# A change to a kernel

A Trainium2 kernel in Tile. Each change is traced through the code before it is run; then its result is given, and at the end why.

## The kernel

This version passes the check below. Lines that stand in the diff are not repeated here, as marked.

~~~python
import math
from contextlib import ExitStack
import concourse.bass as bass
import concourse.tile as tile
from concourse import mybir
from concourse.masks import make_identity
from concourse._compat import with_exitstack
F32 = mybir.dt.float32
I32 = mybir.dt.int32
AF = mybir.ActivationFunctionType
ALU = mybir.AluOpType
AX = mybir.AxisListType
PSUM = bass.MemoryType.PSUM
P = 128
D = 256
NH = 16
HD = 16
BLK = 16
FF = 704
HF = FF // 2
HC = [(0, 128), (128, 128), (256, 96)]
HP = 384
LN_EPS = 1e-5
EXP_BITS = 0x7F800000
MAGIC = 1.5 * 2.0**22
BELOW = 1.0 - 2.0**-21
def blocks(ap, n=BLK):
    return ap.rearrange("p (g e) -> p g e", e=n)
def over_blocks(ap, n=BLK):
    return ap.unsqueeze(2).to_broadcast([ap.shape[0], ap.shape[1], n])
@with_exitstack
def kernel_body(
    ctx: ExitStack,
    tc: tile.TileContext,
    x: bass.AP,
    a_wqT: bass.AP,
    a_wkT: bass.AP,
    a_wvT: bass.AP,
    a_wq: bass.AP,
    a_wk: bass.AP,
    a_bq: bass.AP,
    a_bk: bass.AP,
    a_bv: bass.AP,
    a_mapT: bass.AP,
    b_wqT: bass.AP,
    b_wkT: bass.AP,
    b_wvT: bass.AP,
    b_wwT: bass.AP,
    b_wrT: bass.AP,
    b_woT: bass.AP,
    b_bq: bass.AP,
    b_bk: bass.AP,
    b_bv: bass.AP,
    b_bw: bass.AP,
    b_br: bass.AP,
    b_bo: bass.AP,
    w_gate: bass.AP,
    w_up: bass.AP,
    w_down: bass.AP,
    out: bass.AP,
):
# ... lines 62 to 74 stand in the diff
    def ps_mm(name):
# ... lines 76 to 91 stand in the diff
    def load_wT(dst, src):
        nc.scalar.dma_start(dst, src.rearrange("(c p) n -> p c n", p=P))
    def load_row(dst, src):
        nc.scalar.dma_start(dst, src.unsqueeze(0).to_broadcast([P, src.shape[0]]))
    wgT = one([P, KC, FF], "wgT")
    wuT = one([P, KC, FF], "wuT")
# ... lines 98 to 129 stand in the diff
    def transpose_group(dst, src, name):
        for c in range(KC):
            tp = ps_tp(f"{name}_{c}")
            for s in range(S):
                nc.tensor.transpose(
                    tp[:, s * P : (s + 1) * P], src[:, s, c * P : (c + 1) * P], ident
                )
            nc.scalar.copy(dst[:, c, :], tp)
    def quantize(pool, src, dst, p, n, name, wide=1024):
        g = n // BLK
        amax = pool.tile([P, wide // BLK], F32, tag="amax", name=f"amax_{name}")[:p, :g]
        sc = pool.tile([P, wide // BLK], F32, tag="sc", name=f"sc_{name}")[:p, :g]
        rs = pool.tile([P, wide // BLK], F32, tag="rs", name=f"rs_{name}")[:p, :g]
        a = pool.tile([P, wide], F32, tag="qa", name=f"qa_{name}")[:p, :n]
        m = pool.tile([P, wide], F32, tag="qm", name=f"qm_{name}")[:p, :n]
        nc.vector.tensor_reduce(
            amax, blocks(src), AX.X, ALU.max, apply_absolute_value=True
        )
        nc.vector.tensor_scalar(sc, amax, 1.0 / 6.0, 1e-12, ALU.mult, ALU.max)
        nc.vector.reciprocal(rs, sc)
        nc.vector.scalar_tensor_tensor(
            blocks(a), blocks(src), BELOW, over_blocks(rs), ALU.mult, ALU.mult
        )
        nc.vector.tensor_scalar(
            m.bitcast(I32), a.bitcast(I32), EXP_BITS, None, ALU.bitwise_and
        )
        nc.vector.tensor_scalar(m, m, 1.0, MAGIC, ALU.max, ALU.mult)
        nc.vector.tensor_add(a, a, m)
        nc.vector.tensor_sub(a, a, m)
        scb = over_blocks(sc)
        a = blocks(a)
        if len(dst.shape) == 4:
            a = a.rearrange("p (h g) e -> p h g e", h=dst.shape[1])
            scb = scb.rearrange("p (h g) e -> p h g e", h=dst.shape[1])
        nc.gpsimd.tensor_mul(dst, a, scb)
    def prepare_ffn(pool):
        R = FF // 8
        for w, wT, name in ((w_gate, wgT, "g"), (w_up, wuT, "u")):
            for i in range(4):
                raw = pool.tile([P, FF], F32, tag="wraw", name=f"w{name}{i}")[:R, : 2 * D]
                nc.gpsimd.dma_start(
                    raw.rearrange("p (t k) -> p t k", t=2),
# ... lines 172 to 178 stand in the diff
                        nc.tensor.transpose(
                            tp[:, (2 * c + t) * R : (2 * c + t + 1) * R],
                            wq[:, t * D + c * P : t * D + (c + 1) * P],
                            ident[:R, :R],
                        )
                nc.scalar.copy(
                    wT[:, :, 2 * R * i : 2 * R * (i + 1)],
                    tp[:, : 4 * R].rearrange("p (c n) -> p c n", c=2),
                )
        for i in range(2):
# ... lines 189 to 195 stand in the diff
                    nc.tensor.transpose(
                        tp[:n, c * P : (c + 1) * P],
                        wq[:, h * HF + at : h * HF + at + n],
                        ident,
                    )
                nc.scalar.copy(
                    wdT[:, 3 * h : 3 * h + 2, i * P : (i + 1) * P],
                    tp[:, : 2 * P].rearrange("p (c n) -> p c n", c=2),
                )
                n = HC[2][1]
# ... lines 206 to 222 stand in the diff
            mapT = one([P, KC, P], "mapT", ap1)
            nc.gpsimd.memset(mapT, 0.0)
            for h in range(NH):
                o = (h % 8) * HD
# ... lines 227 to 232 stand in the diff
            load_row(grow[:, :D], a_bq)
            load_row(grow[:, D:], a_bk)
# ... lines 235 to 248 stand in the diff
                        nc.tensor.matmul(
                            gram[c][:, : D + 1 - c * P],
                            xn[:, s, c * P : (c + 1) * P],
# ... lines 252 to 259 stand in the diff
            g01 = one([P, P], "g01", ap1)
            nc.vector.tensor_scalar_mul(g01, gram[0][:, P:D], 2.0)
            g11 = one([P, P], "g11", ap1)
            nc.vector.tensor_copy(g11, gram[1][:, :P])
            sums = one([P, KC], "sums", ap1)
            nc.vector.tensor_scalar_mul(sums[:, 0:1], gram[0][:, D : D + 1], 2.0)
            nc.vector.tensor_scalar_mul(sums[:, 1:2], gram[1][:, P : P + 1], 2.0)
            prod = one([P, KC, 2 * D], "prod", ap1)
            for c in range(KC):
                mm = ps_mm(f"gw{c}")
                if c == 0:
                    nc.tensor.matmul(mm, g00, wqkA[:, 0, :], start=True, stop=True)
                else:
                    nc.tensor.matmul(mm, g01, wqkA[:, 0, :], start=True, stop=False)
                    nc.tensor.matmul(mm, g11, wqkA[:, 1, :], start=False, stop=True)
                nc.vector.scalar_tensor_tensor(
                    prod[:, c, :], grow, sums[:, c : c + 1], mm, ALU.mult, ALU.add
                )
            nc.vector.tensor_mul(prod, prod, wqkA)
            part = one([P, 2], "part", ap1)
            nc.vector.tensor_reduce(
                part, prod.rearrange("p c (t m) -> p t c m", t=2), AX.XY, ALU.add
            )
            tot = ps_mm("tot")
            nc.tensor.matmul(tot[:, 0:2], ones, part, start=True, stop=True)
            nc.vector.tensor_mul(grow, grow, grow)
            ssq = one([P, 2], "ssq", ap1)
            nc.vector.tensor_reduce(
# ... lines 288 to 301 stand in the diff
            )
            bmat = one([P, 4, P], "bmat", ap1)
            nc.vector.tensor_copy(bmat, bcol.unsqueeze(2).to_broadcast([P, 4, P]))
            def fold(dst, lhs):
                for t in range(2):
                    mm = ps_mm(f"fold{t}")
                    for c in range(KC):
                        nc.tensor.matmul(
                            mm[:, c * P : (c + 1) * P],
                            lhs(t, c),
                            mapT[:, c, :],
                            start=True,
                            stop=True,
                        )
                    if t == 0:
                        nc.vector.tensor_scalar_mul(dst, mm[:, :D], rn[:, 0:1])
                    else:
                        nc.vector.scalar_tensor_tensor(
                            dst, mm[:, :D], rn[:, 1:2], dst, ALU.mult, ALU.add
                        )
# ... lines 322 to 563 stand in the diff
    (_A + "Wq", (1, 0)),
    (_A + "Wk", (1, 0)),
    (_A + "Wv", (1, 0)),
    (_A + "Wq", (0, 1)),
    (_A + "Wk", (0, 1)),
    (_A + "bq", (0,)),
    (_A + "bk", (0,)),
    (_A + "bv", (0,)),
    (_A + "weights", (0, 2, 1)),
    (_B + "Wq_w", (1, 0)),
    (_B + "Wk_w", (1, 0)),
    (_B + "Wv_w", (1, 0)),
    (_B + "Ww_w", (1, 0)),
    (_B + "Wr_w", (1, 0)),
    (_B + "Wo_w", (1, 0)),
    (_B + "Wq_b", (0,)),
    (_B + "Wk_b", (0,)),
    (_B + "Wv_b", (0,)),
    (_B + "Ww_b", (0,)),
    (_B + "Wr_b", (0,)),
    (_B + "Wo_b", (0,)),
    (_F + "w_gate", (0, 1)),
    (_F + "w_up", (0, 1)),
    (_F + "w_down", (0, 1)),
]
def kernel(**inputs):
    import numpy as _np
    import concourse.bacc as _bacc
    import concourse.tile as _tile
    from concourse import mybir as _mybir
    from concourse.bass_utils import run_bass_kernel_spmd as _run
    nc = _bacc.Bacc("TRN2", target_bir_lowering=False, num_devices=1)
    arrays, args = {}, []
    for i, (name, axes) in enumerate(_INS):
        a = _np.ascontiguousarray(_np.transpose(_np.asarray(inputs[name]), axes))
        key = f"in_{i}_{name}_dram"
        arrays[key] = a
        args.append(
            nc.dram_tensor(key, a.shape, _mybir.dt.from_np(a.dtype), kind="ExternalInput").ap()
        )
    shape = _np.shape(inputs["L0_attn_a_x"])
    args.append(nc.dram_tensor("out_0_dram", shape, F32, kind="ExternalOutput").ap())
    with _tile.TileContext(nc) as tc:
        kernel_body(tc, *args)
    r = _run(nc, [arrays], core_ids=[0])
    return r.results[0]["out_0_dram"]
~~~

## The check

Each version is built for the chip and then run in the instruction-level simulator with its race detector on. The run must end, and the outputs must be finite and agree with the reference within bounds. A version can fail by a data race, a semaphore race, a deadlock, NaN or inf, wrong values, a read of memory that it has not written, or a refusal by the build. The simulator fills memory that was never written with NaN and refuses most reads of bytes that still belong to an earlier tile. Tile gives a tile its slot at its first write; tiles of one tag take their slots in the order in which the code first writes them, while other ready work may be reordered; a deadlock over slots is found when the kernel is built.

## Change 1, to the kernel above

~~~diff
--- before.py
+++ after.py
@@ -62,13 +62,13 @@
     nc = tc.nc
     S, NB, _ = x.shape
     NJ = NB // P
-    NT = NJ * S
     GT = S * P
-    CH = 4
     KC = D // P
+    NV = D + 2 * NH
     wp = ctx.enter_context(tc.tile_pool(name="w", bufs=1))
-    xp = ctx.enter_context(tc.tile_pool(name="x", bufs=1))
+    xp = ctx.enter_context(tc.tile_pool(name="x", bufs=8))
     small = ctx.enter_context(tc.tile_pool(name="small", bufs=4))
+    fp = ctx.enter_context(tc.tile_pool(name="f", bufs=2))
     ps = ctx.enter_context(tc.tile_pool(name="ps", bufs=2, space=PSUM))
     def one(shape, name, pool=wp, dtype=F32):
         return pool.tile(shape, dtype, tag=name, name=name)
@@ -76,16 +76,19 @@
         return ps.tile([P, 512], F32, tag="mm", name=name, bufs=4)
     def ps_tp(name):
         return ps.tile([P, 512], F32, tag="tp", name=name, bufs=2)
-    def ps_out(name):
-        return ps.tile([P, 512], F32, tag="o", name=name, bufs=2)
+    def ps_side(name):
+        return ps.tile([P, 512], F32, tag="side", name=name, bufs=2)
+    def group_tile(name):
+        return fp.tile([P, S, D], F32, tag="tok", name=name, bufs=4)
+    def turned_tile(name):
+        return fp.tile([P, KC, GT], F32, tag="turned", name=name, bufs=6)
     ident = one([P, P], "ident")
     make_identity(nc, ident)
-    nhalf = one([P, 4 * S], "nhalf")
+    nhalf = one([P, S], "nhalf")
     nc.gpsimd.memset(nhalf, -0.5)
-    xj = []
-    for j in range(NJ):
-        xj.append(one([P, S, D], f"x{j}", xp))
-    def load_x(j):
+    xj = {}
+    def load_x(j, name):
+        xj[j] = xp.tile([P, S, D], F32, tag="x", name=f"{name}{j}")
         nc.sync.dma_start(
             xj[j], x[:, j * P : (j + 1) * P, :].rearrange("s p d -> p s d")
         )
@@ -98,32 +101,45 @@
     wdT = one([P, 6, D], "wdT")
     wvz = one([P, KC, 2 * D], "wvz")
     bvz = one([P, 2 * D], "bvz")
-    stats = [one([P, CH * S, 2], f"stats{c}") for c in range(NJ // CH)]
-    rstds = [one([P, CH * S], f"rstd{c}") for c in range(NJ // CH)]
-    def take_stats(j, s):
-        bn = small.tile([P, 6], F32, tag="bn", name=f"bn_{j}_{s}")
-        nc.vector.bn_stats(bn, xj[j][:, s, :])
-        nc.vector.bn_aggr(stats[j // CH][:, (j % CH) * S + s, :], bn)
-    def take_rstd(c, lo, n):
-        v = small.tile([P, CH * S], F32, tag="vare", name=f"vare_{c}_{lo}")[:, :n]
-        t = small.tile([P, CH * S], F32, tag="newt", name=f"newt_{c}_{lo}")[:, :n]
-        y = rstds[c][:, lo : lo + n]
-        nc.gpsimd.tensor_scalar(
-            v, stats[c][:, lo : lo + n, 1], 1.0, LN_EPS, ALU.mult, ALU.add
-        )
-        nc.gpsimd.tensor_tensor(y, v, nhalf[:, :n], ALU.pow)
+    wqkB = one([P, KC, 2 * D], "wqkB")
+    wvgB = one([P, KC, NV], "wvgB")
+    woB = one([P, KC, D], "woB")
+    bqkB = one([P, 2 * D], "bqkB")
+    bvgB = one([P, NV], "bvgB")
+    boB = one([P, D], "boB")
+    lb = one([P, 1], "lb")
+    hqs = [one([P, 2, HP], f"hq{i}", fp) for i in range(3)]
+    for hq in hqs:
+        nc.gpsimd.memset(hq[:, :, HF:], 0.0)
+    norms = {}
+    def new_norm(key, pool=small, bufs=6):
+        kw = dict(bufs=bufs) if pool is small else {}
+        tag = "" if pool is small else f"{key[0]}{key[1]}"
+        mv = pool.tile([P, S, 2], F32, tag="mv" + tag, name=f"mv_{key[0]}{key[1]}", **kw)
+        rstd = pool.tile([P, S], F32, tag="rstd" + tag, name=f"rstd_{key[0]}{key[1]}", **kw)
+        norms[key] = mv, rstd
+    def take_stats(key, xs, s):
+        bn = small.tile([P, 6], F32, tag="bn", name=f"bn_{key[0]}{key[1]}_{s}")
+        nc.vector.bn_stats(bn, xs)
+        nc.vector.bn_aggr(norms[key][0][:, s, :], bn)
+    def take_rstd(key):
+        mv, y = norms[key]
+        v = small.tile([P, S], F32, tag="vare", name=f"vare_{key[0]}{key[1]}")
+        t = small.tile([P, S], F32, tag="newt", name=f"newt_{key[0]}{key[1]}")
+        nc.gpsimd.tensor_scalar(v, mv[:, :, 1], 1.0, LN_EPS, ALU.mult, ALU.add)
+        nc.gpsimd.tensor_tensor(y, v, nhalf, ALU.pow)
         nc.gpsimd.tensor_mul(t, y, y)
         nc.gpsimd.tensor_mul(t, t, v)
         nc.gpsimd.tensor_scalar(t, t, -0.5, 1.5, ALU.mult, ALU.add)
         nc.gpsimd.tensor_mul(y, y, t)
-    def normalize(dst, j):
+    def normalize(dst, key, j):
+        mv, rstd = norms[key]
         for s in range(S):
-            i = (j % CH) * S + s
             nc.vector.tensor_scalar(
                 dst[:, s, :],
                 xj[j][:, s, :],
-                stats[j // CH][:, i, 0:1],
-                rstds[j // CH][:, i : i + 1],
+                mv[:, s, 0:1],
+                rstd[:, s : s + 1],
                 ALU.subtract,
                 ALU.mult,
             )
@@ -172,7 +188,7 @@
                     w[2 * R * i : 2 * R * (i + 1), :].rearrange("(t p) k -> p t k", p=R),
                 )
                 wq = pool.tile([P, FF], F32, tag="wq", name=f"wq{name}{i}")[:R, : 2 * D]
-                quantize(pool, raw, blocks(wq), R, 2 * D, f"w{name}{i}", FF)
+                quantize(fp, raw, blocks(wq), R, 2 * D, f"w{name}{i}")
                 tp = ps_tp(f"tpw{name}{i}")
                 for c in range(KC):
                     for t in range(2):
@@ -189,7 +205,7 @@
             raw = pool.tile([P, FF], F32, tag="wraw", name=f"wd{i}")
             nc.gpsimd.dma_start(raw, w_down[i * P : (i + 1) * P, :])
             wq = pool.tile([P, FF], F32, tag="wq", name=f"wqd{i}")
-            quantize(pool, raw, blocks(wq), P, FF, f"wd{i}", FF)
+            quantize(fp, raw, blocks(wq), P, FF, f"wd{i}")
             for h in range(2):
                 tp = ps_tp(f"tpwd{i}{h}")
                 for c, (at, n) in enumerate(HC):
@@ -206,17 +222,17 @@
                 nc.scalar.copy(
                     wdT[:n, 3 * h + 2, i * P : (i + 1) * P], tp[:n, 2 * P : 3 * P]
                 )
-    def linear_attention_a():
-        with tc.tile_pool(name="a1", bufs=1) as ap1, tc.tile_pool(name="a2", bufs=2) as ap2:
+    def attention_a_sums():
+        with tc.tile_pool(name="a1", bufs=1) as ap1:
             wqkA = one([P, KC, 2 * D], "wqkA", ap1)
-            load_x(0)
-            load_wT(wqkA[:, :, :D], a_wqT)
-            load_wT(wqkA[:, :, D:], a_wkT)
+            for j in range(NJ):
+                load_x(j, "xa")
+                if j == 0:
+                    load_wT(wqkA[:, :, :D], a_wqT)
+                    load_wT(wqkA[:, :, D:], a_wkT)
             bcol = one([P, 4], "bcol", ap1)
             nc.scalar.dma_start(bcol[:, 0:2], a_bq.rearrange("(c p) -> p c", p=P))
             nc.scalar.dma_start(bcol[:, 2:4], a_bk.rearrange("(c p) -> p c", p=P))
-            for j in range(1, NJ):
-                load_x(j)
             wnat = one([P, 2, KC, D], "wnat", ap1)
             load_wT(wnat[:, 0], a_wq)
             load_wT(wnat[:, 1], a_wk)
@@ -227,6 +243,18 @@
                 nc.gpsimd.dma_start(mapT[o : o + HD, h // 8, o : o + HD], a_mapT[h])
             load_wT(wvz[:, :, :D], a_wvT)
             load_row(bvz[:, :D], a_bv)
+            load_wT(wqkB[:, :, :D], b_wqT)
+            load_wT(wqkB[:, :, D:], b_wkT)
+            load_wT(wvgB[:, :, :D], b_wvT)
+            load_wT(wvgB[:, :, D : D + NH], b_wwT)
+            load_wT(wvgB[:, :, D + NH :], b_wrT)
+            load_wT(woB, b_woT)
+            load_row(bqkB[:, :D], b_bq)
+            load_row(bqkB[:, D:], b_bk)
+            load_row(bvgB[:, :D], b_bv)
+            load_row(bvgB[:, D : D + NH], b_bw)
+            load_row(bvgB[:, D + NH :], b_br)
+            load_row(boB, b_bo)
             ones = one([P, P], "ones", ap1)
             nc.gpsimd.memset(ones, 1.0)
             grow = one([P, 2 * D], "grow", ap1)
@@ -235,14 +263,14 @@
             xna = [one([P, S, D + 1], f"xna{i}", ap1) for i in range(2)]
             for t in xna:
                 nc.gpsimd.memset(t[:, :, D:], 1.0)
-            gram = [ps_out(f"gram{c}") for c in range(KC)]
-            xnT = []
+            gram = [ps_side(f"gram{c}") for c in range(KC)]
             for j in range(NJ):
+                new_norm(("a", j), wp)
                 for s in range(S):
-                    take_stats(j, s)
-                take_rstd(j // CH, (j % CH) * S, S)
+                    take_stats(("a", j), xj[j][:, s, :], s)
+                take_rstd(("a", j))
                 xn = xna[j % 2]
-                normalize(xn[:, :, :D], j)
+                normalize(xn[:, :, :D], ("a", j), j)
                 for s in range(S):
                     edge = dict(start=(j + s == 0), stop=(j == NJ - 1 and s == S - 1))
                     for c in range(KC):
@@ -252,8 +280,6 @@
                             xn[:, s, c * P :],
                             **edge,
                         )
-                xnT.append(one([P, KC, GT], f"xnT{j}", ap1))
-                transpose_group(xnT[j], xn[:, :, :D], f"tpA{j}")
             prepare_ffn(ap1)
             g00 = one([P, P], "g00", ap1)
             nc.vector.tensor_copy(g00, gram[0][:, :P])
@@ -288,14 +314,13 @@
                 ssq, grow.rearrange("p (t m) -> p t m", t=2), AX.X, ALU.add
             )
             nc.vector.scalar_tensor_tensor(
-                ssq, ssq, float(NT * P), tot[:, 0:2], ALU.mult, ALU.add
+                ssq, ssq, float(NJ * S * P), tot[:, 0:2], ALU.mult, ALU.add
             )
             rn = one([P, 2], "rn", ap1)
             nc.scalar.activation(rn, ssq, AF.Sqrt)
             nc.vector.reciprocal(rn, rn)
             nc.vector.tensor_mul(ssq, ssq, rn)
             nc.vector.tensor_mul(ssq, ssq, rn)
-            lb = one([P, 1], "lb", ap1)
             nc.vector.tensor_reduce(lb, ssq, AX.X, ALU.add)
             nc.vector.tensor_scalar(
                 lb, lb, -0.5, -math.log(HD), ALU.mult, ALU.add
@@ -322,242 +347,251 @@
             for e in range(KC):
                 fold(wvz[:, e, D:], lambda t, c: wnat[:, t, c, e * P : (e + 1) * P])
             fold(bvz[:, D:], lambda t, c: bmat[:, 2 * t + c, :])
-            for j in range(NJ):
-                for h in range(S // 2):
-                    vz = ap2.tile([P, 2, 2 * D], F32, tag="vz", name=f"vz{j}_{h}")
-                    for i in range(2):
-                        s = 2 * h + i
-                        mm = ps_mm(f"vzp{j}_{s}")
-                        for c in range(KC):
-                            nc.tensor.matmul(
-                                mm,
-                                xnT[j][:, c, s * P : (s + 1) * P],
-                                wvz[:, c, :],
-                                start=(c == 0),
-                                stop=(c == KC - 1),
-                            )
-                        nc.vector.tensor_add(vz[:, i, :], mm, bvz)
-                    e = ap2.tile([P, 2, D], F32, tag="e", name=f"e{j}_{h}")
-                    nc.scalar.activation(e, vz[:, :, D:], AF.Exp, bias=lb)
-                    st = small.tile([P, 2 * NH], F32, tag="st", name=f"st{j}_{h}")
-                    nc.vector.tensor_reduce(
-                        st, e.rearrange("p i (n m) -> p (i n) m", m=HD), AX.X, ALU.add
+    def attention_a(j):
+        xnT = turned_tile(f"xnT{j}")
+        def begin():
+            load_x(j, "x")
+            xn = group_tile(f"xnA{j}")
+            normalize(xn, ("a", j), j)
+            transpose_group(xnT, xn, f"tpA{j}")
+            new_norm(("f1", j))
+        def half(h):
+            vz = fp.tile([P, 2, 2 * D], F32, tag="vz", name=f"vz{j}_{h}")
+            for i in range(2):
+                s = 2 * h + i
+                mm = ps_side(f"vzp{j}_{s}")
+                for c in range(KC):
+                    nc.tensor.matmul(
+                        mm,
+                        xnT[:, c, s * P : (s + 1) * P],
+                        wvz[:, c, :],
+                        start=(c == 0),
+                        stop=(c == KC - 1),
                     )
-                    rst = small.tile([P, 2 * NH], F32, tag="rst", name=f"rst{j}_{h}")
-                    nc.vector.reciprocal(rst, st)
-                    def by_head(ap):
-                        return ap.rearrange("p i (n m) -> p i n m", m=HD)
-                    def heads(ap):
-                        return over_blocks(ap).rearrange("p (i n) m -> p i n m", i=2)
-                    nc.gpsimd.tensor_mul(by_head(e), by_head(vz[:, :, :D]), heads(st))
-                    nc.gpsimd.tensor_mul(by_head(e), by_head(e), heads(rst))
-                    xs = xj[j][:, 2 * h : 2 * h + 2, :]
-                    nc.vector.tensor_add(xs, xs, e)
-                    for i in range(2):
-                        take_stats(j, 2 * h + i)
-    def ffn(k, last):
-        with tc.tile_pool(name=f"f{k}", bufs=2) as fp:
-            hqs = [one([P, 2, HP], f"hq{k}_{i}", fp) for i in range(3)]
-            for hq in hqs:
-                nc.gpsimd.memset(hq[:, :, HF:], 0.0)
-            xqT, hT = {}, {}
-            def project_in(j):
-                if j % CH == 0:
-                    take_rstd(j // CH, 0, CH * S)
-                xn = fp.tile([P, S, D], F32, tag="xn", name=f"xn{k}_{j}")
-                normalize(xn, j)
-                xq = fp.tile([P, S, D], F32, tag="xq", name=f"xq{k}_{j}")
-                quantize(
-                    fp,
-                    xn.rearrange("p s d -> p (s d)"),
-                    blocks(xq.rearrange("p s d -> p (s d)")),
-                    P,
-                    S * D,
-                    f"x{k}_{j}",
-                )
-                xqT[j] = fp.tile([P, KC, GT], F32, tag="xqT", name=f"xqT{k}_{j}")
-                transpose_group(xqT[j], xq, f"tpF{k}_{j}")
-            def hidden(t):
-                j, s = divmod(t, S)
-                h = fp.tile([P, FF], F32, tag="h", name=f"h{k}_{t}")
-                for half in range(2):
-                    cols = slice(half * HF, (half + 1) * HF)
-                    g = ps_mm(f"g{k}_{t}_{half}")
-                    u = ps_mm(f"u{k}_{t}_{half}")
-                    for c in range(KC):
-                        lhs = xqT[j][:, c, s * P : (s + 1) * P]
-                        edge = dict(start=(c == 0), stop=(c == KC - 1))
-                        nc.tensor.matmul(g[:, :HF], lhs, wgT[:, c, cols], **edge)
-                        nc.tensor.matmul(u[:, :HF], lhs, wuT[:, c, cols], **edge)
-                    sil = fp.tile([P, HF], F32, tag="sil", name=f"sil{k}_{t}_{half}")
-                    nc.scalar.activation(sil, g[:, :HF], AF.Silu)
-                    nc.vector.tensor_mul(h[:, cols], sil, u[:, :HF])
-                hq = hqs[t % 3]
-                quantize(
-                    fp,
-                    h,
-                    hq[:, :, :HF].rearrange("p h (g e) -> p h g e", e=BLK),
-                    P,
-                    FF,
-                    f"h{k}_{t}",
-                )
-            def project_out(t):
-                j, s = divmod(t, S)
-                hq = hqs[t % 3]
-                hqT = fp.tile([P, 6, P], F32, tag="hqT", name=f"hqT{k}_{t}")
-                for half in range(2):
-                    tp = ps_tp(f"tph{k}_{t}_{half}")
-                    for c in range(3):
-                        nc.tensor.transpose(
-                            tp[:, c * P : (c + 1) * P],
-                            hq[:, half, c * P : (c + 1) * P],
-                            ident,
-                        )
-                    nc.scalar.copy(
-                        hqT[:, 3 * half : 3 * half + 3, :],
-                        tp[:, :HP].rearrange("p (c n) -> p c n", c=3),
+                nc.vector.tensor_add(vz[:, i, :], mm, bvz)
+            e = fp.tile([P, 2, D], F32, tag="e", name=f"e{j}_{h}")
+            nc.scalar.activation(e, vz[:, :, D:], AF.Exp, bias=lb)
+            st = small.tile([P, 2 * NH], F32, tag="st", name=f"st{j}_{h}")
+            nc.vector.tensor_reduce(
+                st, e.rearrange("p i (n m) -> p (i n) m", m=HD), AX.X, ALU.add
+            )
+            rst = small.tile([P, 2 * NH], F32, tag="rst", name=f"rst{j}_{h}")
+            nc.vector.reciprocal(rst, st)
+            def by_head(ap):
+                return ap.rearrange("p i (n m) -> p i n m", m=HD)
+            def heads(ap):
+                return over_blocks(ap).rearrange("p (i n) m -> p i n m", i=2)
+            nc.gpsimd.tensor_mul(by_head(e), by_head(vz[:, :, :D]), heads(st))
+            nc.gpsimd.tensor_mul(by_head(e), by_head(e), heads(rst))
+            xs = xj[j][:, 2 * h : 2 * h + 2, :]
+            nc.vector.tensor_add(xs, xs, e)
+            for i in range(2):
+                take_stats(("f1", j), xj[j][:, 2 * h + i, :], 2 * h + i)
+        return [begin, lambda: half(0), lambda: half(1)]
+    xqT = {}
+    def ffn_in(k, j):
+        key = (f"f{k}", j)
+        def begin():
+            take_rstd(key)
+            xn = group_tile(f"xn{k}_{j}")
+            normalize(xn, key, j)
+            xq = group_tile(f"xq{k}_{j}")
+            quantize(
+                fp,
+                xn.rearrange("p s d -> p (s d)"),
+                blocks(xq.rearrange("p s d -> p (s d)")),
+                P,
+                S * D,
+                f"x{k}_{j}",
+            )
+            xqT[key] = turned_tile(f"xqT{k}_{j}")
+            transpose_group(xqT[key], xq, f"tpF{k}_{j}")
+            if k == 1:
+                new_norm(("b", j))
+        return [begin]
+    n_hidden = [0]
+    def ffn(k, j, s):
+        key = (f"f{k}", j)
+        tag = f"{k}_{j}_{s}"
+        hq = hqs[n_hidden[0] % 3]
+        n_hidden[0] += 1
+        h = fp.tile([P, FF], F32, tag="h", name=f"h{tag}")
+        for half in range(2):
+            cols = slice(half * HF, (half + 1) * HF)
+            g = ps_mm(f"g{tag}_{half}")
+            u = ps_mm(f"u{tag}_{half}")
+            for c in range(KC):
+                lhs = xqT[key][:, c, s * P : (s + 1) * P]
+                edge = dict(start=(c == 0), stop=(c == KC - 1))
+                nc.tensor.matmul(g[:, :HF], lhs, wgT[:, c, cols], **edge)
+                nc.tensor.matmul(u[:, :HF], lhs, wuT[:, c, cols], **edge)
+            sil = fp.tile([P, HF], F32, tag="sil", name=f"sil{tag}_{half}")
+            nc.scalar.activation(sil, g[:, :HF], AF.Silu)
+            nc.vector.tensor_mul(h[:, cols], sil, u[:, :HF])
+        quantize(
+            fp,
+            h,
+            hq[:, :, :HF].rearrange("p h (g e) -> p h g e", e=BLK),
+            P,
+            FF,
+            f"h{tag}",
+        )
+        def project_out():
+            hqT = fp.tile([P, 6, P], F32, tag="hqT", name=f"hqT{tag}")
+            for half in range(2):
+                tp = ps_tp(f"tph{tag}_{half}")
+                for c in range(3):
+                    nc.tensor.transpose(
+                        tp[:, c * P : (c + 1) * P],
+                        hq[:, half, c * P : (c + 1) * P],
+                        ident,
                     )
-                o = ps_out(f"o{k}_{t}")
-                for i in range(6):
-                    n = HC[i % 3][1]
+                nc.scalar.copy(
+                    hqT[:, 3 * half : 3 * half + 3, :],
+                    tp[:, :HP].rearrange("p (c n) -> p c n", c=3),
+                )
+            o = ps_side(f"o{tag}")
+            for i in range(6):
+                n = HC[i % 3][1]
+                nc.tensor.matmul(
+                    o[:, :D], hqT[:n, i, :], wdT[:n, i, :], start=(i == 0), stop=(i == 5)
+                )
+            xs = xj[j][:, s, :]
+            nc.vector.tensor_add(xs, xs, o[:, :D])
+            if k == 2:
+                nc.sync.dma_start(out[s, j * P : (j + 1) * P, :], xs)
+            else:
+                take_stats(("b", j), xs, s)
+        return project_out
+    def attention_b(j):
+        key = ("b", j)
+        xT = {}
+        def begin():
+            take_rstd(key)
+            xn = group_tile(f"xnB{j}")
+            normalize(xn, key, j)
+            nc.gpsimd.tensor_add(
+                xj[j], xj[j], boB.unsqueeze(1).to_broadcast([P, S, D])
+            )
+            xT[0] = turned_tile(f"xTB{j}")
+            transpose_group(xT[0], xn, f"tpB{j}")
+            xT["qk"] = bp.tile([P, S, 2 * D], F32, tag="qk", name=f"qk{j}", bufs=1)
+            xT["vg"] = bp.tile([P, S, NV], F32, tag="vg", name=f"vg{j}")
+            new_norm(("f2", j))
+        def project_in(s):
+            a, b = ps_side(f"qkp{j}_{s}"), ps_side(f"vgp{j}_{s}")
+            for m, w in ((a, wqkB), (b[:, :NV], wvgB)):
+                for c in range(KC):
                     nc.tensor.matmul(
-                        o[:, :D], hqT[:n, i, :], wdT[:n, i, :], start=(i == 0), stop=(i == 5)
+                        m,
+                        xT[0][:, c, s * P : (s + 1) * P],
+                        w[:, c, :],
+                        start=(c == 0),
+                        stop=(c == KC - 1),
+                    )
+            nc.vector.tensor_add(xT["qk"][:, s, :], a, bqkB)
+            nc.vector.tensor_add(xT["vg"][:, s, :], b[:, :NV], bvgB)
+        def norms_and_gates():
+            q2 = xT["qk"].rearrange("p s f -> p (s f)")
+            n2 = S * 2 * NH
+            ss = bp.tile([P, n2], F32, tag="ss", name=f"ss{j}")
+            for i in range(2):
+                half = slice(i * S * D, (i + 1) * S * D)
+                sq = bp.tile([P, S * D], F32, tag="pp", name=f"sqB{j}_{i}", bufs=3)
+                nc.scalar.activation(sq, q2[:, half], AF.Square)
+                nc.vector.tensor_reduce(
+                    ss[:, i * n2 // 2 : (i + 1) * n2 // 2], blocks(sq), AX.X, ALU.add
+                )
+            nc.vector.tensor_scalar_max(ss, ss, 1e-24)
+            rn = bp.tile([P, n2], F32, tag="rnB", name=f"rnB{j}")
+            nc.scalar.activation(rn, ss, AF.Sqrt)
+            nc.vector.reciprocal(rn, rn)
+            nc.gpsimd.tensor_mul(blocks(q2), blocks(q2), over_blocks(rn))
+            xT["gate"] = bp.tile([P, S, 2 * NH], F32, tag="gate", name=f"gate{j}")
+            nc.scalar.activation(xT["gate"], xT["vg"][:, :, D:], AF.Sigmoid)
+            xT["sc"] = bp.tile([P, S, S * NH], F32, tag="scB", name=f"scB{j}")
+            xT["ob"] = group_tile(f"ob{j}")
+        def scores(s):
+            qk, sc, gate = xT["qk"], xT["sc"], xT["gate"]
+            pr = bp.tile([P, S, D], F32, tag="pp", name=f"pr{j}_{s}", bufs=3)
+            nc.vector.tensor_mul(
+                pr, qk[:, s : s + 1, :D].to_broadcast([P, S, D]), qk[:, :, D:]
+            )
+            nc.vector.tensor_reduce(
+                sc[:, s, :], pr.rearrange("p s (n e) -> p (s n) e", e=HD), AX.X, ALU.add
+            )
+            scs = sc[:, s, :].rearrange("p (t n) -> p t n", n=NH)
+            nc.gpsimd.tensor_mul(scs, scs, gate[:, :, :NH])
+            nc.gpsimd.tensor_mul(
+                scs, scs, gate[:, s : s + 1, NH:].to_broadcast([P, S, NH])
+            )
+        def mix(s):
+            pv = bp.tile([P, S, D], F32, tag="pp", name=f"pv{j}_{s}", bufs=3)
+            nc.gpsimd.tensor_mul(
+                pv.rearrange("p t (n e) -> p t n e", e=HD),
+                xT["vg"][:, :, :D].rearrange("p t (n e) -> p t n e", e=HD),
+                over_blocks(xT["sc"][:, s, :]).rearrange("p (t n) e -> p t n e", n=NH),
+            )
+            nc.vector.tensor_reduce(
+                xT["ob"][:, s, :], pv.rearrange("p t f -> p f t"), AX.X, ALU.add
+            )
+        def project_out():
+            oT = turned_tile(f"oT{j}")
+            transpose_group(oT, xT["ob"], f"tpO{j}")
+            for s in range(S):
+                o = ps_side(f"oB{j}_{s}")
+                for c in range(KC):
+                    nc.tensor.matmul(
+                        o[:, :D],
+                        oT[:, c, s * P : (s + 1) * P],
+                        woB[:, c, :],
+                        start=(c == 0),
+                        stop=(c == KC - 1),
                     )
                 xs = xj[j][:, s, :]
                 nc.vector.tensor_add(xs, xs, o[:, :D])
-                if last:
-                    nc.sync.dma_start(out[s, j * P : (j + 1) * P, :], xs)
-                else:
-                    take_stats(j, s)
-            project_in(0)
-            for t in range(NT + 1):
-                if t < NT:
-                    hidden(t)
-                if t % S == 1 and t // S + 1 < NJ:
-                    project_in(t // S + 1)
-                if t >= 1:
-                    project_out(t - 1)
-    def linear_attention_b():
-        with tc.tile_pool(name="b", bufs=2) as bp:
-            NV = D + 2 * NH
-            xT, qk, vg, ob = {}, {}, {}, {}
-            def project_in(j):
-                if j % CH == 0:
-                    take_rstd(j // CH, 0, CH * S)
-                xn = bp.tile([P, S, D], F32, tag="xn", name=f"xnB{j}")
-                normalize(xn, j)
-                nc.gpsimd.tensor_add(
-                    xj[j], xj[j], boB.unsqueeze(1).to_broadcast([P, S, D])
-                )
-                xT = bp.tile([P, KC, GT], F32, tag="xT", name=f"xTB{j}")
-                transpose_group(xT, xn, f"tpB{j}")
-                qk[j] = bp.tile([P, S, 2 * D], F32, tag="qk", name=f"qk{j}")
-                vg[j] = bp.tile([P, S, NV], F32, tag="vg", name=f"vg{j}")
-                for s in range(S):
-                    a, b = ps_mm(f"qkp{j}_{s}"), ps_mm(f"vgp{j}_{s}")
-                    for c in range(KC):
-                        lhs = xT[:, c, s * P : (s + 1) * P]
-                        edge = dict(start=(c == 0), stop=(c == KC - 1))
-                        nc.tensor.matmul(a, lhs, wqkB[:, c, :], **edge)
-                        nc.tensor.matmul(b[:, :NV], lhs, wvgB[:, c, :], **edge)
-                    nc.vector.tensor_add(qk[j][:, s, :], a, bqkB)
-                    nc.vector.tensor_add(vg[j][:, s, :], b[:, :NV], bvgB)
-            def attend(j):
-                q2 = qk[j].rearrange("p s f -> p (s f)")
-                n2 = S * 2 * NH
-                ss = bp.tile([P, n2], F32, tag="ss", name=f"ss{j}")
-                for i in range(2):
-                    half = slice(i * S * D, (i + 1) * S * D)
-                    sq = bp.tile([P, S * D], F32, tag="sq", name=f"sqB{j}_{i}")
-                    nc.scalar.activation(sq, q2[:, half], AF.Square)
-                    nc.vector.tensor_reduce(
-                        ss[:, i * n2 // 2 : (i + 1) * n2 // 2], blocks(sq), AX.X, ALU.add
-                    )
-                nc.vector.tensor_scalar_max(ss, ss, 1e-24)
-                rn = bp.tile([P, n2], F32, tag="rnB", name=f"rnB{j}")
-                nc.scalar.activation(rn, ss, AF.Sqrt)
-                nc.vector.reciprocal(rn, rn)
-                nc.gpsimd.tensor_mul(blocks(q2), blocks(q2), over_blocks(rn))
-                gate = bp.tile([P, S, 2 * NH], F32, tag="gate", name=f"gate{j}")
-                nc.scalar.activation(gate, vg[j][:, :, D:], AF.Sigmoid)
-                sc = bp.tile([P, S, S * NH], F32, tag="scB", name=f"scB{j}")
-                for s in range(S):
-                    pr = bp.tile([P, S, D], F32, tag="pr", name=f"pr{j}_{s}")
-                    nc.vector.tensor_mul(
-                        pr,
-                        qk[j][:, s : s + 1, :D].to_broadcast([P, S, D]),
-                        qk[j][:, :, D:],
-                    )
-                    nc.vector.tensor_reduce(
-                        sc[:, s, :],
-                        pr.rearrange("p s (n e) -> p (s n) e", e=HD),
-                        AX.X,
-                        ALU.add,
-                    )
-                for s in range(S):
-                    scs = sc[:, s, :].rearrange("p (t n) -> p t n", n=NH)
-                    nc.gpsimd.tensor_mul(scs, scs, gate[:, :, :NH])
-                    nc.gpsimd.tensor_mul(
-                        scs, scs, gate[:, s : s + 1, NH:].to_broadcast([P, S, NH])
-                    )
-                ob[j] = bp.tile([P, S, D], F32, tag="ob", name=f"ob{j}")
-                for s in range(S):
-                    pv = bp.tile([P, S, D], F32, tag="pv", name=f"pv{j}_{s}")
-                    nc.gpsimd.tensor_mul(
-                        pv.rearrange("p t (n e) -> p t n e", e=HD),
-                        vg[j][:, :, :D].rearrange("p t (n e) -> p t n e", e=HD),
-                        over_blocks(sc[:, s, :]).rearrange("p (t n) e -> p t n e", n=NH),
-                    )
-                    nc.vector.tensor_reduce(
-                        ob[j][:, s, :], pv.rearrange("p t f -> p f t"), AX.X, ALU.add
-                    )
-            def project_out(j):
-                oT = bp.tile([P, KC, GT], F32, tag="oT", name=f"oT{j}")
-                transpose_group(oT, ob[j], f"tpO{j}")
-                for s in range(S):
-                    o = ps_out(f"oB{j}_{s}")
-                    for c in range(KC):
-                        nc.tensor.matmul(
-                            o[:, :D],
-                            oT[:, c, s * P : (s + 1) * P],
-                            woB[:, c, :],
-                            start=(c == 0),
-                            stop=(c == KC - 1),
-                        )
-                    xs = xj[j][:, s, :]
-                    nc.vector.tensor_add(xs, xs, o[:, :D])
-                    take_stats(j, s)
-            project_in(0)
-            for j in range(NJ + 1):
-                if j + 1 < NJ:
-                    project_in(j + 1)
-                if j < NJ:
-                    attend(j)
-                if j >= 1:
-                    project_out(j - 1)
-    linear_attention_a()
-    wb = ctx.enter_context(tc.tile_pool(name="wb", bufs=1))
-    wqkB = one([P, KC, 2 * D], "wqkB", wb)
-    wvgB = one([P, KC, D + 2 * NH], "wvgB", wb)
-    woB = one([P, KC, D], "woB", wb)
-    bqkB = one([P, 2 * D], "bqkB", wb)
-    bvgB = one([P, D + 2 * NH], "bvgB", wb)
-    boB = one([P, D], "boB", wb)
-    load_wT(wqkB[:, :, :D], b_wqT)
-    load_wT(wqkB[:, :, D:], b_wkT)
-    load_wT(wvgB[:, :, :D], b_wvT)
-    load_wT(wvgB[:, :, D : D + NH], b_wwT)
-    load_wT(wvgB[:, :, D + NH :], b_wrT)
-    load_wT(woB, b_woT)
-    load_row(bqkB[:, :D], b_bq)
-    load_row(bqkB[:, D:], b_bk)
-    load_row(bvgB[:, :D], b_bv)
-    load_row(bvgB[:, D : D + NH], b_bw)
-    load_row(bvgB[:, D + NH :], b_br)
-    load_row(boB, b_bo)
-    ffn(1, last=False)
-    linear_attention_b()
-    ffn(2, last=True)
+                take_stats(("f2", j), xs, s)
+        return [
+            begin,
+            *(lambda s=s: project_in(s) for s in range(S)),
+            norms_and_gates,
+            *(lambda s=s: scores(s) for s in range(S)),
+            *(lambda s=s: mix(s) for s in range(S)),
+            project_out,
+        ]
+    pending = []
+    attention_a_sums()
+    bp = ctx.enter_context(tc.tile_pool(name="b", bufs=2))
+    for j in range(-2, NJ + 3):
+        sides = []
+        for stage, i in (
+            (attention_a, j + 2),
+            (lambda i: ffn_in(1, i), j + 1),
+            (lambda i: ffn_in(2, i), j - 2),
+            (attention_b, j - 1),
+        ):
+            if 0 <= i < NJ:
+                sides.append(stage(i))
+        tiles = [
+            (k, i, s)
+            for s in range(S)
+            for k, i in ((1, j), (2, j - 3))
+            if 0 <= i < NJ
+        ]
+        pieces = [
+            (n / len(side), piece) for side in sides for n, piece in enumerate(side)
+        ]
+        pieces.sort(key=lambda p: p[0])
+        for t, tile_of in enumerate(tiles):
+            rest = ffn(*tile_of)
+            while pieces and pieces[0][0] * len(tiles) <= t:
+                pieces.pop(0)[1]()
+            if pending:
+                pending.pop()()
+            pending.append(rest)
+        for _, piece in pieces:
+            piece()
+    pending.pop()()
 _A, _B, _F = "L0_attn_a_", "L0_attn_b_", "L0_ffn_"
 _INS = [
     (_A + "x", (0, 1, 2)),
~~~

### Trace

1. The diff, hunk by hunk.
- Setup: `xp` becomes tag "x" with 8 buffers. Pool `fp` is new, with tags "tok" (4) and "turned" (6). `ps_out` becomes `ps_side` (2 banks). `nhalf` shrinks to `[P, S]`.
- Weights: the second attention's weights, `lb` and `hqs` are made at the top. `new_norm` makes one `mv` and one `rstd` per key, tags "mv" and "rstd" in `small`, 6 buffers, or `wp` for key "a".
- `prepare_ffn`: quantize scratch moves to `fp`.
- `attention_a_sums`: keeps the gram part; loads of the second attention's weights move here.
- `attention_a`, `ffn_in`, `ffn`, `attention_b` become lists of pieces; `ffn` returns `project_out` for later.
- Driver: a loop from -2 to NJ+2 interleaves pieces with FFN tiles, carrying one deferred `project_out` in `pending`.

2. Shapes. `return [begin, lambda: half(0), lambda: half(1)]` covers two rows of S each, so S is 4 and GT is 512. "x", "tok" and "turned" tiles take 4096 bytes per partition each. NB is not printed, so NJ is not known.

3. PSUM. Tag "mm" has 4 buffers, "tp" 2 and "side" 2, each `[P, 512]` F32, one 2 KiB bank. The total is 8 banks, which the Trainium skill's PSUM page gives as the whole memory. The two `gram` accumulations sit in separate banks, so one `start=True` cannot clear the other's bits. During the sums only `ps_mm` and `ps_tp` are otherwise drawn, so holding both side banks blocks nothing.

4. Space. The named weights in `wp` come to 36736 bytes, x to 32768, `fp` to 94976 (tok 16384, turned 24576, hq 9216, vz 8192, e 4096, scale tiles 1536, qa and qm 16384, h 5632, sil 2816, hqT 6144) and `bp` to 34816. That is 199296, with under 3 KiB for `small` and the norms. The SBUF page leaves about 208 KiB, or 212992 bytes, so roughly 10 KiB remains. Pool `a1` ends before `bp` opens and is of similar size. No refusal is seen here.

5. Does tag "x" run out? In trip j, `attention_a` loads tile j+2; the oldest tile still needed is j-4, through the deferred `project_out` of `(2, j-4, 3)`. Live tiles j-4 to j+2 number 7 against 8 slots. The first-pass tiles "xa" have their last reads in the sums, earlier in the code. No cycle.

6. Does tag "turned" run out? In a full trip, `xqT` of (1, j) and (2, j-3) are read by the tiles, while the four begins write `xnT`, two new `xqT` and `xTB`: 6 live of 6. `oT` is the seventh, at fraction 14/15; `half(1)`, the last reader of `xnT`, stands at 2/3 and so earlier in the code. The slot comes free without `oT`. That closes. "tok": each begin finishes with its tiles through `transpose_group` or `quantize`, and `ob` lives alone from `mix` to `project_out`.

7. Engines. `boB` is added on gpsimd with SBUF operands only; PSUM operands are read by vector and scalar. `nc.vector.tensor_add(vz[:, i, :], mm, bvz)` has one PSUM input. Legal.

8. The order of stages across trips. `attention_b(j-1)` runs in trip j and needs every `project_out` of `(1, j-1, s)`, because that adds the FFN result to `xj` and calls `take_stats(("b", j), xs, s)`. Does the one-deep `pending` ever carry a k=1 tile over the boundary?

Trip 0, by hand. `for k, i in ((1, j), (2, j - 3))` with j=0 gives i=0 and i=-3; the second fails `0 <= i`. So tiles = (1,0,0), (1,0,1), (1,0,2), (1,0,3).
- t=0: pending is empty; `rest` for s=0 is stored.
- t=1: `project_out` s=0 runs; s=1 is stored.
- t=2: s=1 runs; s=2 is stored.
- t=3: s=2 runs; s=3 is stored.
- The trip ends with `project_out` of (1,0,3) still in `pending`; `for _, piece in pieces` does not touch it.

9. Trip 1. Sides are `attention_a(3)`, `ffn_in(1, 2)` and `attention_b(0)`, where NJ allows them. At t=0 `rest = ffn(*tile_of)` runs for (1,1,0). Next is `while pieces and pieces[0][0] * len(tiles) <= t`: every begin has fraction 0, and 0 <= 0, so all begins run now, among them that of `attention_b(0)`. Only afterwards comes `if pending: pending.pop()()`. If NJ is 1 there are no tiles and the pieces run with `pending` untouched, so the same order holds.

`attention_b(0)`'s `begin` calls `take_rstd(("b", 0))`, which issues `nc.gpsimd.tensor_scalar(v, mv[:, :, 1], 1.0, LN_EPS, ...)` over all 4 rows.

10. Who wrote `mv` for ("b", 0)? It is made by `new_norm(("b", j))` in `ffn_in(1, 0)`, trip -1, with no fill. Its writers are `nc.vector.bn_aggr(norms[key][0][:, s, :], bn)` from `project_out` for s = 0, 1, 2. Row s=3 is written by the call still held in `pending`, which the code places after this read. Could the scheduler repair that? Dependencies follow code order, so the later write becomes a write after the read. Row 3 of `mv` is thus read before any write on every schedule.

The slot holds no valid value for row 3: either it is fresh, so NaN, or it is left from an earlier "mv" tile such as f1_0. Only three of four rows of the tile have been written.

11. The consequence continues. `normalize(xn, key, j)` reads `xj[0][:, 3, :]` without the FFN's addition and multiplies by the spoiled `rstd`. The bad row then enters keys and values mixed across all S rows. No data race results, since Tile orders the conflicting accesses.

12. Middle and last trips. From trip 3 on, tiles alternate k=1 and k=2 and end with (2, j-3, 3), so only a k=2 store is carried over and `attention_b` finds all its rows. Trips 0 to 2 end with k=1, so tiles 0 to 2 are hit where they exist. The final `pending.pop()()` finds one entry.

13. Weighing. Space, banks and slots close. The certain fault is the read of row 3 of `mv` for ("b", 0) in trip 1, ahead of its only writer. The forecast is a failure at a read of bytes that this tile never wrote; the next most likely report of the same fault is NaN in the values that follow.

Verdict before the run: it reads memory that it has not written, or goes out of bounds (chance of passing: 4 in 100).

### Result

The version read memory that it had not written, or went out of bounds.

~~~text
RuntimeError: Attempt to read data for sbuf tensor mv_b0_1164 (id: 286) accessed memory that's partially uninitialized
~~~

## Trying a fix

Steps 8 to 10 found this: `mv_b0` in the message is the `mv` tile of key ("b", 0), partial because row 3 waits in `pending`. The repair must run the pending `project_out` before any piece of the next trip; moving the pop does this for every tile.

~~~diff
--- before.py
+++ after.py
@@ -585,8 +585,8 @@
         for t, tile_of in enumerate(tiles):
             rest = ffn(*tile_of)
+            if pending:
+                pending.pop()()
             while pieces and pieces[0][0] * len(tiles) <= t:
                 pieces.pop(0)[1]()
-            if pending:
-                pending.pop()()
             pending.append(rest)
         for _, piece in pieces:
~~~

Row 3 now precedes `take_rstd`, and `normalize` sees the FFN's addition. The old indexing by `NJ // CH` with `CH = 4` implies NJ of at least 4, so every trip from 0 on has tiles. No tile grows, and the popped closure needs only `hqT`, "tp" and "side" slots, which come free by themselves. The main risk is a second fault in the later stages, which the early stop never reached. Chance of passing: 86 in 100.

The patched version passed the check.

The run confirms that the whole program is built and agrees with the reference; the patched version was not run on a chip. The patch cures the fault. It gives up starting pieces ahead of the carried call; a flush of `pending` at each trip's end would also do. "before any piece" is too wide: only `attention_b`'s `begin` needs it. "needs only" is false: `take_stats` also takes "bn" and writes an "mv" tile.

## Why change 1 failed

Tile's dependencies follow code order. A call that the code places after a read cannot supply what that read needs, so a carried `project_out` has to be placed before the stage that takes its statistics. Before the change, `ffn(1, last=False)` ended, its last `project_out` included, before `linear_attention_b()`.

A chip would be harmed (not run): Tile keeps the late write behind the read, so garbage statistics and an `xj` row lacking the FFN term enter the attention.

The trace in hindsight. Steps 8 to 10 decided it.

Step 4 is false at "hq 9216". Pool `fp` has `bufs=2`, and each of the three hq tags holds two slots of 3072 bytes, so hq takes 18432. `fp` is then 104192, not 94976, and the sum 208512, not 199296. Of about 208 KiB, about 4,300 bytes remain before `small` and the norms, and less after them, not "roughly 10 KiB". The build still accepted it, and the patched version, which changes no tile, passed.

Step 10 left open whether the slot was fresh or held an earlier "mv" tile. The order of first writes, f1_0, f1_1, b_0, makes it the third tile over six buffers, so the slot may well be fresh.

Step 12 is too wide at "From trip 3 on, tiles alternate k=1 and k=2": trips NJ to NJ+2 hold only k=2 tiles. What it concludes about the carried call still holds.

To carry over. When a software pipeline carries a deferred call across a trip boundary, check by hand whether any piece that the code places before that call is at last issued reads what the call writes.
